# Re-staging the value, normalise and output-transpose steps of the FFN attention pipeline across the PE, ACT and DVE queues

A Trainium2 kernel in raw Bass, reviewed for correctness before it was run.

## The reference

~~~python
import numpy as np
import jax
import jax.numpy as jnp
def _softmax(x, axis=-1):
    return jax.nn.softmax(x, axis=axis)
def _gelu(x):
    return jax.nn.gelu(x, approximate=True)
def _silu(x):
    return jax.nn.silu(x)
def _sigmoid(x):
    return jax.nn.sigmoid(x)
def _layernorm(x, axis=-1, eps=1e-05):
    m = jnp.mean(x, axis=axis, keepdims=True)
    v = jnp.var(x, axis=axis, keepdims=True)
    return (x - m) / jnp.sqrt(v + eps)
def _scatter_add(tgt, idx, src, axis=0):
    return tgt.at[idx].add(src)
def _segment_sum(src, seg, n):
    return jax.ops.segment_sum(src, seg, n)
kernel_name = 'mk_xattn_ffn_d1_seqx_r8_f9d2fc'
def setup_inputs(seed: int=0):
    np.random.seed(seed)
    _w = jnp.asarray
    def _rec_inputs():
        import jax
        import jax.numpy as jnp
        _rk = jax.random.key(seed)
        x = 0.002226 + 0.9996 * jax.random.normal(jax.random.fold_in(_rk, 1), (64, 64, 128), jnp.float32)
        _lenS = 64 - jax.random.randint(jax.random.fold_in(_rk, 7), (64,), 0, max(1, 64 // 4) + 1, jnp.int32)
        _lenS2 = 64 - jax.random.randint(jax.random.fold_in(_rk, 8), (64,), 0, max(1, 64 // 4) + 1, jnp.int32)
        _ctx_1024P = jax.random.normal(jax.random.fold_in(_rk, 11), (64, 16, 128), jnp.float32)
        _ctx_1024c = jax.random.dirichlet(jax.random.fold_in(_rk, 511), 0.3 * jnp.ones((16,), jnp.float32), (64, 64))
        _ctx_1024t = jnp.einsum('bsk,bkd->bsd', _ctx_1024c, _ctx_1024P)
        _ctx_1024t = _ctx_1024t * jax.lax.rsqrt(jnp.mean(jnp.square(_ctx_1024t)) + 1e-12) * 0.953939
        ctx_1024 = -7.10856e-05 + 0.999911 * (_ctx_1024t + 0.3 * jax.random.normal(jax.random.fold_in(_rk, 611), (64, 64, 128), jnp.float32))
        return (x, ctx_1024)
    x, ctx_1024 = _rec_inputs()
    def _L0_xattn_setup():
        import jax, jax.numpy as jnp
        import numpy as np
        DIM = 128
        HEAD_DIM = 64
        NUM_HEADS = 8
        INNER = HEAD_DIM * NUM_HEADS
        ROT_DIM = HEAD_DIM
        ROPE_BASE = 10000.0
        EPS = 1e-05
        def layer_norm(x, g, b):
            mu = jnp.mean(x, axis=-1, keepdims=True)
            var = jnp.var(x, axis=-1, keepdims=True)
            return (x - mu) * jax.lax.rsqrt(var + EPS) * g + b
        def rope_rotate_k(k):
            n = k.shape[1]
            half = ROT_DIM // 2
            inv_freq = 1.0 / ROPE_BASE ** (jnp.arange(0, ROT_DIM, 2, dtype=jnp.float32) / ROT_DIM)
            theta = jnp.arange(n, dtype=jnp.float32)[:, None] * inv_freq[None, :]
            angles = jnp.concatenate([theta, theta], axis=-1)
            cos = jnp.cos(angles)[None, :, None, :].astype(k.dtype)
            sin = jnp.sin(angles)[None, :, None, :].astype(k.dtype)
            k_rope, k_pass = (k[..., :ROT_DIM], k[..., ROT_DIM:])
            neg_half = jnp.concatenate([-k_rope[..., half:], k_rope[..., :half]], axis=-1)
            k_rope = k_rope * cos + neg_half * sin
            return jnp.concatenate([k_rope, k_pass], axis=-1)
        key = jax.random.key(seed)
        ks = jax.random.split(key, 5)
        b, n, m = (8, 1024, 64)
        s = 1.0 / np.sqrt(DIM)
        return {'x': jax.random.normal(ks[0], (b, n, DIM), jnp.float32), 'latents': jax.random.normal(ks[1], (b, m, DIM), jnp.float32), 'gamma_x': jnp.ones((DIM,), jnp.float32), 'beta_x': jnp.zeros((DIM,), jnp.float32), 'gamma_l': jnp.ones((DIM,), jnp.float32), 'beta_l': jnp.zeros((DIM,), jnp.float32), 'Wq': jax.random.normal(ks[2], (DIM, INNER), jnp.float32) * s, 'Wkv': jax.random.normal(ks[3], (DIM, 2 * INNER), jnp.float32) * s, 'Wo': jax.random.normal(ks[4], (INNER, DIM), jnp.float32) * (1.0 / np.sqrt(INNER))}
    _L0_xattn_all = _L0_xattn_setup()
    _L0_xattn_in = {k: v for k, v in _L0_xattn_all.items() if k in ('gamma_x', 'beta_x', 'gamma_l', 'beta_l', 'Wq', 'Wkv', 'Wo')}
    del _L0_xattn_all
    def _L0_ffn_setup():
        import jax, jax.numpy as jnp
        import numpy as np
        B, S, H, NH, E, F = (4, 128, 128, 16, 8, 512)
        D = H // NH
        EPS = 1e-05
        def _layernorm(x, g, b):
            mu = jnp.mean(x, axis=-1, keepdims=True)
            var = jnp.var(x, axis=-1, keepdims=True)
            return (x - mu) * jax.lax.rsqrt(var + EPS) * g + b
        key = jax.random.key(seed)
        ks = jax.random.split(key, 16)
        s = 0.02
        return {'x': jax.random.normal(ks[0], (B, S, H), jnp.float32), 'ln1_g': jnp.ones((H,), jnp.float32), 'ln1_b': jnp.zeros((H,), jnp.float32), 'ln2_g': jnp.ones((H,), jnp.float32), 'ln2_b': jnp.zeros((H,), jnp.float32), 'wq': jax.random.normal(ks[1], (H, H), jnp.float32) * s, 'bq': jnp.zeros((H,), jnp.float32), 'wk': jax.random.normal(ks[2], (H, H), jnp.float32) * s, 'bk': jnp.zeros((H,), jnp.float32), 'wv': jax.random.normal(ks[3], (H, H), jnp.float32) * s, 'bv': jnp.zeros((H,), jnp.float32), 'wo': jax.random.normal(ks[4], (H, H), jnp.float32) * s, 'bo': jnp.zeros((H,), jnp.float32), 'gate_w': jax.random.normal(ks[5], (H, E), jnp.float32) * s, 'gate_b': jnp.zeros((E,), jnp.float32), 'w1': jax.random.normal(ks[6], (E, H, F), jnp.float32) * s, 'b1': jnp.zeros((E, F), jnp.float32), 'w2': jax.random.normal(ks[7], (E, F, H), jnp.float32) * s, 'b2': jnp.zeros((E, H), jnp.float32)}
    _L0_ffn_all = _L0_ffn_setup()
    _L0_ffn_in = {k: v for k, v in _L0_ffn_all.items() if k in ('ln1_g', 'ln1_b', 'ln2_g', 'ln2_b', 'wq', 'bq', 'wk', 'bk', 'wv', 'bv', 'wo', 'bo', 'gate_w', 'gate_b', 'w1', 'b1', 'w2', 'b2')}
    del _L0_ffn_all
    return {'x': x, 'ctx_1024': ctx_1024, 'L0_xattn_gamma_x': _L0_xattn_in['gamma_x'], 'L0_xattn_beta_x': _L0_xattn_in['beta_x'], 'L0_xattn_gamma_l': _L0_xattn_in['gamma_l'], 'L0_xattn_beta_l': _L0_xattn_in['beta_l'], 'L0_xattn_Wq': _L0_xattn_in['Wq'], 'L0_xattn_Wkv': _L0_xattn_in['Wkv'], 'L0_xattn_Wo': _L0_xattn_in['Wo'], 'L0_ffn_ln1_g': _L0_ffn_in['ln1_g'], 'L0_ffn_ln1_b': _L0_ffn_in['ln1_b'], 'L0_ffn_ln2_g': _L0_ffn_in['ln2_g'], 'L0_ffn_ln2_b': _L0_ffn_in['ln2_b'], 'L0_ffn_wq': _L0_ffn_in['wq'], 'L0_ffn_bq': _L0_ffn_in['bq'], 'L0_ffn_wk': _L0_ffn_in['wk'], 'L0_ffn_bk': _L0_ffn_in['bk'], 'L0_ffn_wv': _L0_ffn_in['wv'], 'L0_ffn_bv': _L0_ffn_in['bv'], 'L0_ffn_wo': _L0_ffn_in['wo'], 'L0_ffn_bo': _L0_ffn_in['bo'], 'L0_ffn_gate_w': _L0_ffn_in['gate_w'], 'L0_ffn_gate_b': _L0_ffn_in['gate_b'], 'L0_ffn_w1': _L0_ffn_in['w1'], 'L0_ffn_b1': _L0_ffn_in['b1'], 'L0_ffn_w2': _L0_ffn_in['w2'], 'L0_ffn_b2': _L0_ffn_in['b2']}
def reference(x, ctx_1024, L0_xattn_gamma_x, L0_xattn_beta_x, L0_xattn_gamma_l, L0_xattn_beta_l, L0_xattn_Wq, L0_xattn_Wkv, L0_xattn_Wo, L0_ffn_ln1_g, L0_ffn_ln1_b, L0_ffn_ln2_g, L0_ffn_ln2_b, L0_ffn_wq, L0_ffn_bq, L0_ffn_wk, L0_ffn_bk, L0_ffn_wv, L0_ffn_bv, L0_ffn_wo, L0_ffn_bo, L0_ffn_gate_w, L0_ffn_gate_b, L0_ffn_w1, L0_ffn_b1, L0_ffn_w2, L0_ffn_b2):
    import jax
    import jax.numpy as jnp
    def _L0_xattn_ref(x, latents, gamma_x, beta_x, gamma_l, beta_l, Wq, Wkv, Wo):
        import jax, jax.numpy as jnp
        import numpy as np
        DIM = 128
        HEAD_DIM = 64
        NUM_HEADS = 8
        INNER = HEAD_DIM * NUM_HEADS
        ROT_DIM = HEAD_DIM
        ROPE_BASE = 10000.0
        EPS = 1e-05
        def layer_norm(x, g, b):
            mu = jnp.mean(x, axis=-1, keepdims=True)
            var = jnp.var(x, axis=-1, keepdims=True)
            return (x - mu) * jax.lax.rsqrt(var + EPS) * g + b
        def rope_rotate_k(k):
            n = k.shape[1]
            half = ROT_DIM // 2
            inv_freq = 1.0 / ROPE_BASE ** (jnp.arange(0, ROT_DIM, 2, dtype=jnp.float32) / ROT_DIM)
            theta = jnp.arange(n, dtype=jnp.float32)[:, None] * inv_freq[None, :]
            angles = jnp.concatenate([theta, theta], axis=-1)
            cos = jnp.cos(angles)[None, :, None, :].astype(k.dtype)
            sin = jnp.sin(angles)[None, :, None, :].astype(k.dtype)
            k_rope, k_pass = (k[..., :ROT_DIM], k[..., ROT_DIM:])
            neg_half = jnp.concatenate([-k_rope[..., half:], k_rope[..., :half]], axis=-1)
            k_rope = k_rope * cos + neg_half * sin
            return jnp.concatenate([k_rope, k_pass], axis=-1)
        b, n, _ = x.shape
        m = latents.shape[1]
        h, d = (NUM_HEADS, HEAD_DIM)
        scale = d ** (-0.5)
        xn = layer_norm(x, gamma_x, beta_x)
        ln = layer_norm(latents, gamma_l, beta_l)
        q = (ln @ Wq).reshape(b, m, h, d)
        kv_x = xn @ Wkv
        k_x, v_x = (kv_x[..., :INNER], kv_x[..., INNER:])
        kv_l = ln @ Wkv
        k_l, v_l = (kv_l[..., :INNER], kv_l[..., INNER:])
        k_x = k_x.reshape(b, n, h, d)
        v_x = v_x.reshape(b, n, h, d)
        k_x = rope_rotate_k(k_x)
        q = jnp.transpose(q, (0, 2, 1, 3)) * scale
        k_x = jnp.transpose(k_x, (0, 2, 1, 3))
        v_x = jnp.transpose(v_x, (0, 2, 1, 3))
        k_l = jnp.transpose(k_l.reshape(b, m, h, d), (0, 2, 1, 3))
        v_l = jnp.transpose(v_l.reshape(b, m, h, d), (0, 2, 1, 3))
        k = jnp.concatenate([k_x, k_l], axis=2)
        v = jnp.concatenate([v_x, v_l], axis=2)
        sim = jnp.einsum('bhid,bhjd->bhij', q, k)
        attn = jax.nn.softmax(sim, axis=-1)
        out = jnp.einsum('bhij,bhjd->bhid', attn, v)
        out = jnp.transpose(out, (0, 2, 1, 3)).reshape(b, m, INNER)
        return out @ Wo
    def _L0_ffn_ref(x, ln1_g, ln1_b, ln2_g, ln2_b, wq, bq, wk, bk, wv, bv, wo, bo, gate_w, gate_b, w1, b1, w2, b2):
        import jax, jax.numpy as jnp
        import numpy as np
        B, S, H, NH, E, F = (4, 128, 128, 16, 8, 512)
        D = H // NH
        EPS = 1e-05
        def _layernorm(x, g, b):
            mu = jnp.mean(x, axis=-1, keepdims=True)
            var = jnp.var(x, axis=-1, keepdims=True)
            return (x - mu) * jax.lax.rsqrt(var + EPS) * g + b
        b, s, h = x.shape
        hn = _layernorm(x, ln1_g, ln1_b)
        q = (hn @ wq + bq).reshape(b, s, NH, D).transpose(0, 2, 1, 3)
        k = (hn @ wk + bk).reshape(b, s, NH, D).transpose(0, 2, 1, 3)
        v = (hn @ wv + bv).reshape(b, s, NH, D).transpose(0, 2, 1, 3)
        scores = jnp.einsum('bhqd,bhkd->bhqk', q, k) / jnp.sqrt(jnp.float32(D))
        attn = jax.nn.softmax(scores, axis=-1)
        o = jnp.einsum('bhqk,bhkd->bhqd', attn, v)
        o = o.transpose(0, 2, 1, 3).reshape(b, s, h)
        x = x + (o @ wo + bo)
        hn2 = _layernorm(x, ln2_g, ln2_b).reshape(-1, h)
        logits = hn2 @ gate_w + gate_b
        idx = jnp.argmax(logits, axis=-1)
        mid = jax.nn.relu(jnp.einsum('th,ehf->etf', hn2, w1) + b1[:, None, :])
        y = jnp.einsum('etf,efh->eth', mid, w2) + b2[:, None, :]
        moe = y[idx, jnp.arange(hn2.shape[0])]
        return x + moe.reshape(b, s, h)
    x = x + _L0_xattn_ref(ctx_1024, _layernorm(x, axis=-1), L0_xattn_gamma_x, L0_xattn_beta_x, L0_xattn_gamma_l, L0_xattn_beta_l, L0_xattn_Wq, L0_xattn_Wkv, L0_xattn_Wo)
    x = x + _L0_ffn_ref(_layernorm(x, axis=-1), L0_ffn_ln1_g, L0_ffn_ln1_b, L0_ffn_ln2_g, L0_ffn_ln2_b, L0_ffn_wq, L0_ffn_bq, L0_ffn_wk, L0_ffn_bk, L0_ffn_wv, L0_ffn_bv, L0_ffn_wo, L0_ffn_bo, L0_ffn_gate_w, L0_ffn_gate_b, L0_ffn_w1, L0_ffn_b1, L0_ffn_w2, L0_ffn_b2)
    return x
_drawn_inputs = setup_inputs
def setup_inputs(seed=0):
    import zlib
    import numpy as np
    out = dict(_drawn_inputs(seed))
    spreads = {'L0_xattn_gamma_x': (1.0, 0.2),
     'L0_xattn_beta_x': (0.0, 0.1),
     'L0_xattn_gamma_l': (1.0, 0.2),
     'L0_xattn_beta_l': (0.0, 0.1),
     'L0_ffn_ln1_g': (1.0, 0.6),
     'L0_ffn_ln1_b': (0.0, 0.8),
     'L0_ffn_ln2_g': (1.0, 0.2),
     'L0_ffn_ln2_b': (0.0, 0.406),
     'L0_ffn_bq': (0.0, 0.8),
     'L0_ffn_bk': (0.0, 0.8),
     'L0_ffn_bv': (0.0, 0.464),
     'L0_ffn_bo': (0.0, 0.1),
     'L0_ffn_gate_b': (0.0, 0.1),
     'L0_ffn_b1': (0.0, 0.542),
     'L0_ffn_b2': (0.0, 0.1)}
    factors = {'L0_ffn_wq': 8.0, 'L0_ffn_wk': 8.0, 'L0_ffn_wv': 4.866, 'L0_ffn_wo': 3.183}
    for name, (base, spread) in spreads.items():
        noise = np.random.default_rng([zlib.crc32(name.encode()), seed]).standard_normal(out[name].shape)
        drawn = base * np.exp(spread * noise) if base else spread * noise
        out[name] = jnp.asarray(drawn.astype(out[name].dtype))
    for name, factor in factors.items():
        out[name] = (out[name] * factor).astype(out[name].dtype)
    return out
~~~

## The kernel before

This version passed the check below.

Parts that the change does not touch are left out, as marked.

~~~python
from contextlib import ExitStack
import numpy as np
import concourse.bass as bass
from concourse import mybir
F32 = mybir.dt.float32
I32 = mybir.dt.int32
U32 = mybir.dt.uint32
ALU = mybir.AluOpType
ACT = mybir.ActivationFunctionType
AX = mybir.AxisListType
P = 128
B, S, D = 64, 64, 128
XH, XD = 8, 64
PAIRS = XH // 2
FH, FD = 16, 8
QUADS = 4
E, F = 8, 512
FC = F // P
EPS = 1e-5
TILES = B // 2
GB = 4
GROUPS = B // GB
UN = 8
ITER = B // UN
N = B * S
BLOCKS = N // P + E - 1
ROW = 2 * D + 1
NOWHERE = float(1 << 20)
VW = 34
C_ID, C_COS, C_SIN, C_TRI, C_HH = 0, 128, 192, 256, 384
C_E8, C_BLK, C_TOK, C_LNM, C_LNA = 388, 396, 396 + BLOCKS, 397 + BLOCKS, 398 + BLOCKS
C_W = 399 + BLOCKS
R_GX, R_BX, R_GL, R_BL, R_BO, R_G2, R_B2, R_GATE, R_MB2 = 0, 1, 2, 3, 4, 5, 6, 7, 8
R_N = 8 + E
K_G1, K_B1, K_BQ, K_BK, K_BV0, K_BV1, K_G2, K_B2, K_MB1 = range(9)
K_N = K_MB1 + E * FC
# ... lines 37 to 54 left out
def build(nc, kv_rows, x_tiles, consts, rows, cols, proj_w, xo_w, ffn_w, moe_w1, moe_w2, out):
    with ExitStack() as ctx:
        def sb(name, shape, dt=F32):
            return ctx.enter_context(nc.sbuf_tensor(name, shape, dt))
        def psum(name):
            return ctx.enter_context(nc.psum_tensor(name, [P, 512], F32))
        def sem(name):
            return ctx.enter_context(nc.semaphore(name))
# ... lines 63 to 93 left out
        pr = [sb(f"pr{i}", [P, 512]) for i in range(2)]
        prT = [sb(f"prT{i}", [P, 512]) for i in range(2)]
        nmax = [sb(f"nmax{i}", [P, 8]) for i in range(2)]
        esum = [sb(f"esum{i}", [P, 8]) for i in range(2)]
# ... lines 98 to 102 left out
        kT = [sb(f"kT{i}", [P, GB * S]) for i in range(2)]
        vb = [sb(f"vb{i}", [P, GB * QUADS * VW]) for i in range(2)]
        df = kvn
        on = [sb(f"on{i}", [P, S]) for i in range(2)]
# ... lines 107 to 131 left out
        NR = 6
# ... lines 133 to 139 left out
        sorted_rows = nc.dram_tensor("sorted_rows", [BLOCKS * P, ROW], F32).ap()
# ... lines 141 to 187 left out
        def apart(eng):
            eng.nop(nofuse=True)
        def pipeline(eng, slot, first=1):
            for i in range(-1, first):
# ... lines 192 to 221 left out
        f_pT_done = sem("f_pT_done")
        f_o_psum = sem("f_o_psum")
        f_rec = sem("f_rec")
        f_on = sem("f_on")
# ... lines 226 to 283 left out
        def _(sp):
# ... lines 285 to 303 left out
            for n in range(BLOCKS):
                sp.dma_start(sorted_rows[n * P:(n + 1) * P, :], fillb[:]).then_inc(filled, 16)
            with sp.Fori(3, GROUPS // 2) as i:
                for par in range(2):
                    load_kv(2 * i + par, par)
# ... lines 309 to 321 left out
        def _(pool):
            pool.memset(negh[:], -0.5).then_inc(ones_set, 1)
            pool.memset(ones128[:], 1.0).then_inc(ones128_set, 1)
            for i in range(2):
                for p in range(PAIRS):
                    pool.memset(qbd[i][p][:], 0.0)
                pool.memset(vb[i][:], 0.0).then_inc(zeros_set, 1)
            n_set = 2
            for i in range(2):
                v = vb[i].rearrange("p (n w) -> p n w", w=VW)
                for h in range(2):
                    pool.wait_ge(zeros_set, n_set)
# ... lines 334 to 376 left out
            def slot(i, j):
                s, g, jj = UN * i + j, 2 * i + j // GB, j % GB
                if jj == 0 and valid(g + 2, GROUPS):
                    ln_scale(g + 2, j // GB)
                if valid(s, B):
                    normalise(s, j % 2)
                if valid(g + 1, GROUPS):
                    rope_add(GB * (g + 1) + jj, g + 1, (j // GB + 1) % 2, jj)
                if jj == 2 and valid(g + 2, GROUPS):
                    ln_affine(g + 2, j // GB)
            pipeline(pool, slot)
# ... lines 388 to 419 left out
            def slot2(i, j):
                s, g, jj, par = UN * i + j, 2 * i + j // GB, j % GB, j // GB
                if jj == 0 and valid(g + 2, GROUPS):
                    a_scale(g + 2, par)
                if jj == 2 and valid(g + 2, GROUPS):
                    a_bias(g + 2)
                if j % 2 == 1 and valid(t_of(i, j, 5), TILES):
# ... lines 427 to 433 left out
            pool.iota(tokf, pattern=[[P, TILES]], base=0, channel_multiplier=1,
                      allow_small_or_imprecise_dtypes=True).then_inc(tok_set, 1)
            pool.wait_ge(tok_set, 1)
            pool.wait_ge(filled, 16 * BLOCKS)
# ... lines 438 to 454 left out
        def _(act):
# ... lines 456 to 481 left out
            def u_copy(s, i, j):
                act.wait_ge(u_psum, s + 1)
                t = s // 2 if isinstance(s, int) else (UN // 2) * i + (j - 1) // 2
                if j % 2 == 1:
                    wait(act, o_psum, t - 1)
# ... lines 487 to 492 left out
                wait(act, kxr_psum, GB * (g - 1))
                act.activation(kvT[par][:], bX[:], ACT.Copy).then_inc(kvT_ready, 1)
            def slot(i, j):
                s, g, jj = UN * i + j, 2 * i + j // GB, j % GB
                if valid(s, B):
                    exps(s, j % 2)
                if valid(g + 1, GROUPS):
                    queries(GB * (g + 1) + jj, g + 1, (j // GB + 1) % 2, jj)
                if valid(s - 1, B):
                    u_copy(s - 1, i, j)
                if jj == 3 and valid(g + 2, GROUPS):
                    kvT_copy(g + 2, j // GB)
            pipeline(act, slot)
            act.wait_ge(ffn_in, 32)
            def hnT_copy(g, par):
                act.wait_ge(hT_psum, g + 1)
                wait(act, v_psum, g - 1)
                act.activation(hnT[par], bk[4][:, 0:2 * P], ACT.Identity, scale=colv[:, K_G1:K_G1 + 1],
                               bias=colv[:, K_B1:K_B1 + 1]).then_inc(hnT_ready, 1)
            def v_copy(g, par):
                act.wait_ge(v_psum, g + 1)
                wait(act, f_o_psum, GB * (g - 1))
                src = bk[6][:, 0:2 * P].rearrange("p (c a w) -> p c a w", c=2, w=32)
                dst = vb[par].rearrange("p (c b a w) -> p c b a w", c=2, b=2, w=VW)
                for b in range(2):
                    for h in range(2):
                        last = act.activation(dst[64 * h:64 * h + 64, :, b, :, 16 * h:16 * h + 16],
                                              src[64 * b:64 * b + 64, :, :, 16 * h:16 * h + 16], ACT.Copy)
                last.then_inc(v_done, 1)
            def f_exps(s, q):
                act.wait_ge(f_sub, s + 1)
                wait(act, f_pT_psum, s - 1)
                act.activation(pr[q][:], df[q][:], ACT.Exp, scale=float(FD) ** -0.5).then_inc(f_exp, 1)
            def f_pT(s, q):
                act.wait_ge(f_pT_psum, s + 1)
                wait(act, f_o_psum, s - 1)
                act.activation(prT[q][:], bk[2][:], ACT.Copy).then_inc(f_pT_done, 1)
            def oT_copy(s, i, j):
                act.wait_ge(f_onT_psum, s + 1)
                jb = (j - 3) % 4
                if jb % 2 == 0:
                    wait(act, f_wo_psum, t_of(i, j, 3) - 1)
                for h in range(2):
                    last = act.activation(oT[jb // 2][64 * h:64 * h + 64, S * (jb % 2):S * (jb % 2) + S],
                                          bk[3][0:64, 256 + 64 * h:256 + 64 * h + 64], ACT.Identity,
                                          bias=colv[0:64, K_BV0 + h:K_BV0 + h + 1])
                last.then_inc(f_oT_done, 1)
            def gT_copy(t, q):
                act.wait_ge(gT_psum, t + 1)
                wait(act, lg_psum, t - 1)
                act.activation(gT[q][:], bk[7][:, 256:384], ACT.Identity, scale=colv[:, K_G2:K_G2 + 1],
                               bias=colv[:, K_B2:K_B2 + 1]).then_inc(gT_done, 1)
            def slot2(i, j):
                s, g, jj, par = UN * i + j, 2 * i + j // GB, j % GB, j // GB
                if valid(s - 2, B):
                    f_pT(s - 2, j % 2)
                if valid(s - 3, B):
                    oT_copy(s - 3, i, j)
                if valid(s, B):
                    f_exps(s, j % 2)
                if jj == 1 and valid(g + 1, GROUPS):
                    v_copy(g + 1, (par + 1) % 2)
                if jj == 3 and valid(g + 2, GROUPS):
                    hnT_copy(g + 2, par)
                if j % 2 == 1 and valid(t_of(i, j, 7), TILES):
                    gT_copy(t_of(i, j, 7), ((j - 7) // 2) % 2)
            pipeline(act, slot2, first=2)
            act.wait_ge(eid_ready, 1)
            def mid_copy(n, q):
                act.wait_ge(m_1_psum, n + 1)
                wait(act, m_T_psum, n - 1)
                act.activation(mid[q][:], bk[1 + q][:], ACT.Copy).then_inc(m_mid, 1)
            def relu_half(n, q):
                e = expert(act, n)
                act.wait_ge(m_T_psum, n + 1)
                wait(act, m_2_psum, n - 1)
                for c in (0, 1):
                    last = act.activation(mT[q][:, c * P:(c + 1) * P], bk[3][:, c * P:(c + 1) * P], ACT.Relu,
                                          bias=colv[:, bass.ds(e * FC + (K_MB1 + c), 1)])
                last.then_inc(m_T_act, 1)
            def slot3(n, q):
                if valid(n - 1, BLOCKS):
                    relu_half(n - 1, 1 - q)
                if valid(n, BLOCKS):
                    mid_copy(n, q)
            blocks_pipeline(act, slot3)
        @block.vector
        def _(dve):
            dve.wait_ge(consts_in, 16)
            def ln_stats(g, par):
                dve.wait_ge(kv_in[par], 16 * (half_up(g) + 1))
                wait(dve, mv_ready, g)
                for b in range(GB):
                    last = dve.bn_stats(st6[:, 6 * b:6 * b + 6], group(kvraw[par], b))
                last.then_inc(stats_own, 1)
                dve.wait_ge(stats_own, g + 1)
                wait(dve, sc_ready, g - 1)
                apart(dve)
                for b in range(GB):
                    last = dve.bn_aggr(mv[par][:, 2 * b:2 * b + 2], st6[:, 6 * b:6 * b + 6])
                last.then_inc(mv_ready, 1)
            def half_up(g):
                return g // 2 if isinstance(g, int) else g_half[0]
            g_half = [None]
            def ln_apply(g, par):
                dve.wait_ge(sc_ready, g + 1)
                wait(dve, kvT_psum, g - 1)
                wait(dve, kvu_ready, g - 1)
                for b in range(GB):
                    last = dve.tensor_scalar(group(kvn[par], b), group(kvraw[par], b), mv[par][:, 2 * b:2 * b + 1],
                                             sc[par][:, b:b + 1], ALU.subtract, ALU.mult)
                last.then_inc(z_ready, 1)
            def kvu_copy(g, par):
                dve.wait_ge(kvn_ready, g + 1)
                wait(dve, u_psum, GB * (g - 1))
                dve.tensor_copy(kvu[par][:], kvn[par][:]).then_inc(kvu_ready, 1)
            def row_max(s, q):
                dve.wait_ge(s_psum, s + 1)
                wait(dve, exp_done, s - 1)
                dve.tensor_reduce(nmax[q][:, 0:PAIRS], bS[q][:].rearrange("p (a k) -> p a k", a=PAIRS), AX.X,
                                  ALU.max, negate=True).then_inc(max_done, 1)
            def pT_copy(s, q):
                dve.wait_ge(pT_psum, s + 1)
                wait(dve, u_psum, s - 1)
                dve.tensor_copy(prT[q][:], bPT[:]).then_inc(pT_done, 1)
            def rope(n, p):
                dve.wait_ge(kxr_psum, n + 1)
# ... lines 620 to 636 left out
            def slot(i, j):
# ... lines 638 to 641 left out
                if valid(s - 1, B):
                    pT_copy(s - 1, (j - 1) % 2)
                if jj == 0 and valid(g, GROUPS):
                    kvu_copy(g, par)
                if jj == 0 and valid(g + 2, GROUPS):
                    ln_stats(g + 2, par)
                if jj == 1 and valid(g + 2, GROUPS):
                    ln_apply(g + 2, par)
                if valid(s, B):
                    recip(s, j % 2)
                if valid(g + 1, GROUPS):
                    rope(GB * (g + 1) + jj, jj)
                if j % 2 == 1 and valid(t_of(i, j, 3), TILES):
# ... lines 655 to 657 left out
            dve.wait_ge(x1_done, TILES)
            dve.wait_ge(z_ready, GROUPS)
            def a_stats(g, par):
                wait(dve, a_mv, g)
# ... lines 662 to 691 left out
            def f_row_max(s, q):
                dve.wait_ge(f_s_psum, s + 1)
                sv = bS[q][:].rearrange("p (a k) -> p a k", a=8)
                wait(dve, f_sub, s - 1)
                dve.tensor_reduce(nmax[q][:], sv, AX.X, ALU.max, negate=True).then_inc(f_max, 1)
                dve.wait_ge(f_max, s + 1)
                wait(dve, f_exp, s - 1)
                dve.tensor_tensor(df[q].rearrange("p (a k) -> p a k", a=8), sv,
                                  nmax[q].rearrange("p (a k) -> p a k", k=1).to_broadcast([P, 8, S]),
                                  ALU.add).then_inc(f_sub, 1)
            def f_norm(s, q):
                dve.wait_ge(f_o_psum, s + 1)
                wait(dve, f_on, s - 1)
                ov = bk[3][:, 0:QUADS * VW].rearrange("p (a w) -> p a w", w=VW)
                rv = rsum[q].rearrange("p (a two) -> p a two", two=2)
                dve.reciprocal(rv, ov[:, :, 32:34]).then_inc(f_rec, 1)
                dve.wait_ge(f_rec, s + 1)
                wait(dve, f_onT_psum, s - 1)
                for h in range(2):
                    pp = slice(64 * h, 64 * h + 64)
                    last = dve.tensor_tensor(
                        on[q][pp, :].rearrange("p (a b d) -> p a b d", a=QUADS, b=2),
                        ov[pp, :, 0:32].rearrange("p a (b h d) -> p a b h d", b=2, h=2)[:, :, :, h, :],
                        rsum[q][pp, :].rearrange("p (a b d) -> p a b d", a=QUADS, d=1)
                        .to_broadcast([64, QUADS, 2, FD]), ALU.mult)
                last.then_inc(f_on, 1)
            def xf_add(t):
                dve.wait_ge(f_wo_psum, t + 1)
                if isinstance(t, int):
                    dve.wait_ge(a_res, t // 2 + 1)
                else:
                    dve.wait_ge(a_res, a_need[0])
                xv = payx(t, 1)[:, 0, :]
                dve.tensor_tensor(xv, bk[7][:, 0:D], xv, ALU.add).then_inc(xf_done, 1)
            a_need = [None]
            def b_stats(t, par):
                dve.wait_ge(xf_done, t + 1)
                wait(dve, b_mv, t)
                apart(dve)
                dve.bn_stats(st6t[:], payx(t, 1)[:, 0, :]).then_inc(b_own, 1)
                dve.wait_ge(b_own, t + 1)
                wait(dve, b_sc, t - 1)
                wait(dve, b_z, t - 1)
                apart(dve)
                dve.bn_aggr(mvt[par][:], st6t[:]).then_inc(b_mv, 1)
            def b_apply(t, par):
                dve.wait_ge(b_sc, t + 1)
                wait(dve, gT_psum, t - 1)
                wait(dve, b_g, t - 1)
                dve.tensor_scalar(hz[par][:], payx(t, 1)[:, 0, :], mvt[par][:, 0:1], sct[par][:, 0:1],
                                  ALU.subtract, ALU.mult).then_inc(b_z, 1)
            def lg_copy(t):
                dve.wait_ge(lg_psum, t + 1)
                dve.tensor_tensor(lg[:, bass.ts(t, E)], bk[7][:, 128:128 + E],
                                  rowb[:, R_GATE * D:R_GATE * D + E], ALU.add).then_inc(lg_done, 1)
            def slot2(i, j):
                s, g, jj, par = UN * i + j, 2 * i + j // GB, j % GB, j // GB
                if valid(s, B):
                    f_row_max(s, j % 2)
                if j % 2 == 0 and valid(t_of(i, j, 6), TILES):
                    b_apply(t_of(i, j, 6), ((j - 6) // 2) % 2)
                if j % 2 == 0 and valid(t_of(i, j, 8), TILES):
                    lg_copy(t_of(i, j, 8))
                if j % 2 == 1 and valid(t_of(i, j, 5), TILES):
                    t = t_of(i, j, 5)
                    a_need[0] = 2 * i + (j - 5) // 4 + 1
                    xf_add(t)
                if valid(s - 2, B):
                    f_norm(s - 2, j % 2)
                if jj == 0 and valid(g + 1, GROUPS):
                    qk_copy(g + 1, (par + 1) % 2)
                if j % 2 == 1 and valid(t_of(i, j, 5), TILES):
                    b_stats(t_of(i, j, 5), ((j - 5) // 2) % 2)
                if jj == 0 and valid(g + 2, GROUPS):
                    a_stats(g + 2, par)
                if jj == 2 and valid(g + 2, GROUPS):
                    a_apply(g + 2, par)
            pipeline(dve, slot2, first=2)
            steps = [0]
            def step(ins):
                steps[0] += 1
                ins.then_inc(route, 1)
                dve.wait_ge(route, steps[0])
            def te(t):
                return t.rearrange("p (t e) -> p t e", e=E)
            def over_e(t):
                return t.rearrange("p (t e) -> p t e", e=1).to_broadcast([P, TILES, E])
            def over_t(t):
                return t.rearrange("p (t e) -> p t e", t=1).to_broadcast([P, TILES, E])
            dve.wait_ge(lg_done, TILES)
            step(dve.tensor_reduce(rmx[:], te(lg[:]), AX.X, ALU.max))
            step(dve.tensor_tensor(te(ra), te(lg[:]), over_e(rmx[:]), ALU.is_ge))
            step(dve.tensor_tensor(te(rb), te(ra), over_t(cst[:, C_E8:C_E8 + E]), ALU.mult))
            step(dve.tensor_reduce(rmx[:], te(rb), AX.X, ALU.min))
            dve.tensor_tensor(te(oh[:]), over_t(cst[:, C_E8:C_E8 + E]), over_e(rmx[:]),
                              ALU.is_equal).then_inc(oh_ready, 1)
            dve.wait_ge(cnt_psum, 1)
            step(dve.tensor_copy(rcnt, bk[1][:, 0:TILES * E]))
            step(dve.tensor_copy(rpre, bk[0][:, 0:TILES * E]))
            src, dst, k = rcnt, ra, 1
            while k < TILES:
                dve.tensor_copy(dst[:, 0:k * E], src[:, 0:k * E])
                step(dve.tensor_tensor(dst[:, k * E:], src[:, k * E:], src[:, 0:(TILES - k) * E], ALU.add))
                src, dst, k = dst, (rb if dst is ra else ra), 2 * k
            total = src[:, (TILES - 1) * E:TILES * E]
            step(dve.tensor_scalar(sm8[0][:], total, float(P - 1), None, ALU.add))
            step(dve.tensor_copy(i8[0][:], sm8[0][:]))
            step(dve.tensor_scalar(i8[1][:], i8[0][:], 7, None, ALU.arith_shift_right))
            step(dve.tensor_copy(sm8[1][:], i8[1][:]))
            a, b, k = sm8[1], sm8[2], 1
            while k < E:
                dve.tensor_copy(b[:, 0:k], a[:, 0:k])
                step(dve.tensor_tensor(b[:, k:E], a[:, k:E], a[:, 0:E - k], ALU.add))
                a, b, k = b, (sm8[3] if b is sm8[2] else sm8[2]), 2 * k
            step(dve.tensor_tensor(sm8[4][:], a[:], sm8[1][:], ALU.subtract))
            step(dve.tensor_scalar(sm8[5][:], sm8[4][:], float(P), None, ALU.mult))
            step(dve.tensor_tensor(dst, src, rcnt, ALU.subtract))
            step(dve.tensor_tensor(rpre, rpre, dst, ALU.add))
            step(dve.tensor_tensor(te(rpre), te(rpre), over_t(sm8[5][:]), ALU.add))
            step(dve.tensor_tensor(rpre, rpre, oh[:], ALU.mult))
            step(dve.tensor_reduce(posf[:], te(rpre), AX.X, ALU.add))
            dve.tensor_copy(pos[:], posf[:]).then_inc(pos_ready, 1)
            step(dve.tensor_tensor(cmpb.rearrange("p (n e) -> p n e", e=E),
                                   sm8[4].rearrange("p (n e) -> p n e", n=1).to_broadcast([P, BLOCKS, E]),
                                   cst[:, C_BLK:C_BLK + BLOCKS].rearrange("p (n e) -> p n e", e=1)
# ... lines 817 to 832 left out
            def result(n, q, r, e):
# ... lines 834 to 837 left out
                dve.wait_ge(m_yb, n + 1)
                sent = n // 2 if isinstance(n, int) else n_half[0]
                wait(dve, out_sent[q], 16 * sent)
                dve.tensor_copy(ids[q][:], hr[r][:, 2 * D:ROW]).then_inc(m_ids, 1)
                dve.tensor_tensor(ys[q], yb[q], hr[r][:, D:2 * D], ALU.add).then_inc(m_y, 1)
            n_half = [None]
            def slot3(n, k):
                e1 = expert(dve, n - 1) if valid(n - 1, BLOCKS) else None
                e2 = expert(dve, n - 2) if valid(n - 2, BLOCKS) else None
                if valid(n - 2, BLOCKS):
                    result(n - 2, k % 2, (k - 2) % NR, e2)
# ... lines 849 to 861 left out
        def _(pe):
# ... lines 863 to 868 left out
            for h in range(2):
                for p in range(PAIRS):
                    last = pe.matmul(bk[1 + h][:, p * D:(p + 1) * D], wvT[64 * h:64 * h + 64, p * P:(p + 1) * P],
                                     xo[64 * h:64 * h + 64, p * D:(p + 1) * D], start=True, stop=True)
                last.then_inc(wvo_ready, 1)
            pe.wait_ge(wvo_copied, 2)
# ... lines 875 to 880 left out
            def project(n, g, par, p):
# ... lines 882 to 886 left out
                w = slice(p * P, (p + 1) * P)
                pe.matmul(bQ[:, 0:half], wq[:, w], kv[:, :, S:2 * S], start=True, stop=True)
                pe.matmul(bQ[:, half:2 * half], wk[:, w], kv[:, :, S:2 * S], start=True, stop=True).then_inc(qkl_psum, 1)
                wait(pe, rope_mul, n)
                pe.matmul(bK[:, 0:half], wk[:, w], kv[:, :, 0:S], start=True, stop=True)
                pe.matmul(bK[:, half:2 * half], wks[:, w], kv[:, :, 0:S], start=True, stop=True).then_inc(kxr_psum, 1)
            def scores(s, g, par, b, q):
                if b == 0:
# ... lines 895 to 897 left out
                for p in range(PAIRS):
                    last = pe.matmul(bS[q][:, p * P:(p + 1) * P], qbd[par][p][:, b * P:(b + 1) * P],
                                     kk[par][p][:, b * P:(b + 1) * P], start=True, stop=True)
                last.then_inc(s_psum, 1)
            def p_transposes(s, q):
# ... lines 903 to 907 left out
            def values(s, g, par, b, q):
                pe.wait_ge(pT_done, s + 1)
                pe.wait_ge(kvu_ready, g + 1)
                wait(pe, u_done, s)
                pe.matmul(bU[:], group(kvu[par], b), prT[q][:], start=True, stop=True).then_inc(u_psum, 1)
            def outputs(t, q):
                pe.wait_ge(u_done, 2 * t + 2)
# ... lines 915 to 920 left out
            def slot(i, j):
                s, g, jj, par = UN * i + j, 2 * i + j // GB, j % GB, j // GB
                if valid(s, B):
                    scores(s, g, par, jj, j % 2)
                if valid(s - 1, B):
                    p_transposes(s - 1, (j - 1) % 2)
                if valid(g + 1, GROUPS):
                    project(GB * (g + 1) + jj, g + 1, (par + 1) % 2, jj)
                if valid(s - 1, B):
                    gp = g if jj else g - 1
                    values(s - 1, gp, par if jj else (par + 1) % 2, (jj - 1) % GB, (j - 1) % 2)
                if j % 2 == 1 and valid(t_of(i, j, 3), TILES):
                    outputs(t_of(i, j, 3), ((j - 3) // 2) % 2)
                if jj == 3 and valid(g + 2, GROUPS):
                    kv_transposes(g + 2, par)
            pipeline(pe, slot)
            pe.wait_ge(ffn_in, 32)
            pe.wait_ge(x1_done, TILES)
            pe.wait_ge(u_done, B)
            pe.wait_ge(zeros_set, 6)
            def h_transposes(g, par):
                pe.wait_ge(a_z, 2 * g + 2)
                wait(pe, hnT_ready, g)
                for b in range(2):
                    last = pe.transpose(bk[4][:, b * P:(b + 1) * P], h2z[par][:, b * D:(b + 1) * D], ident)
                last.then_inc(hT_psum, 1)
            def qk(g, par):
                pe.wait_ge(hnT_ready, g + 1)
                wait(pe, qk_done, g)
                pe.matmul(bk[5][:, 0:GB * S], fwq, hnT[par], start=True, stop=True)
                pe.matmul(bk[5][:, GB * S:2 * GB * S], fwk, hnT[par], start=True, stop=True).then_inc(qk_psum, 1)
            def v(g, par):
                wait(pe, v_done, g)
                for b in range(2):
                    last = pe.matmul(bk[6][:, b * P:(b + 1) * P], hnT[par][:, b * P:(b + 1) * P], fwv,
                                     start=True, stop=True)
                last.then_inc(v_psum, 1)
            def f_scores_wait(s, g, b):
                if b == 0:
                    pe.wait_ge(qk_done, g + 1)
                wait(pe, f_sub, s - 1)
            def f_scores_quad(s, par, b, q, a):
                if a:
                    pe.wait_ge(f_quad, (QUADS - 1) * s + a)
                pp = slice(32 * a, 32 * a + 32)
                for k in range(2):
                    last = pe.matmul(bS[q][:, (2 * a + k) * S:(2 * a + k + 1) * S],
                                     qm[par][pp, (2 * b + k) * P:(2 * b + k + 1) * P],
                                     kT[par][pp, b * S:(b + 1) * S], start=True, stop=True)
                last.then_inc(f_quad if a < QUADS - 1 else f_s_psum, 1)
            def f_transposes_wait(s):
                pe.wait_ge(f_exp, s + 1)
                wait(pe, f_pT_done, s)
            def f_transpose(s, q, a):
                last = pe.transpose(bk[2][:, a * P:(a + 1) * P], pr[q][:, a * P:(a + 1) * P], ident)
                if a == QUADS - 1:
                    last.then_inc(f_pT_psum, 1)
            def f_values(s, g, par, b, q):
                pe.wait_ge(f_pT_done, s + 1)
                pe.wait_ge(v_done, g + 1)
                wait(pe, f_on, s)
                wait(pe, f_oT_done, s)
                for a in range(QUADS):
                    n = b * QUADS + a
                    last = pe.matmul(bk[3][:, a * VW:(a + 1) * VW], prT[q][:, a * P:(a + 1) * P],
                                     vb[par][:, n * VW:(n + 1) * VW], start=True, stop=True)
                last.then_inc(f_o_psum, 1)
            def on_transpose(s, q):
                pe.wait_ge(f_on, s + 1)
                wait(pe, f_oT_done, s)
                apart(pe)
                pe.transpose(bk[3][0:64, 256:384], on[q][:], ident).then_inc(f_onT_psum, 1)
            def wo(t, q):
                pe.wait_ge(f_oT_done, 2 * t + 2)
                wait(pe, xf_done, t)
                wait(pe, lg_done, t - 1)
                pe.matmul(bk[7][:, 0:D], oT[q][:], fwo, start=True, stop=True).then_inc(f_wo_psum, 1)
            def g_transpose(t, q):
                pe.wait_ge(b_z, t + 1)
                if valid(t + 1, TILES):
                    pe.wait_ge(xf_done, t + 2)
                else:
                    pe.wait_ge(lg_done, t)
                wait(pe, gT_done, t)
                pe.transpose(bk[7][:, 256:384], hz[q][:], ident).then_inc(gT_psum, 1)
            def gate(t, q):
                pe.wait_ge(gT_done, t + 1)
                wait(pe, lg_done, t)
                pe.matmul(bk[7][:, 128:128 + E], gT[q][:], gatew, start=True, stop=True).then_inc(lg_psum, 1)
            def slot2(i, j):
                s, g, jj, par = UN * i + j, 2 * i + j // GB, j % GB, j // GB
                if valid(s, B):
                    f_scores_wait(s, g, jj)
                for a in range(QUADS):
                    if valid(s, B):
                        f_scores_quad(s, par, jj, j % 2, a)
                    if a == 0 and valid(s - 2, B):
                        f_transposes_wait(s - 2)
                    if valid(s - 2, B):
                        f_transpose(s - 2, j % 2, a)
                if valid(s - 3, B):
                    on_transpose(s - 3, (j - 3) % 2)
                if jj == 0 and valid(g + 1, GROUPS):
                    qk(g + 1, (par + 1) % 2)
                if jj == 1 and valid(g + 1, GROUPS):
                    v(g + 1, (par + 1) % 2)
                if j % 2 == 1 and valid(t_of(i, j, 5), TILES):
                    wo(t_of(i, j, 5), ((j - 5) // 2) % 2)
                if jj == 3 and valid(g + 2, GROUPS):
                    h_transposes(g + 2, par)
                if j % 2 == 0 and valid(t_of(i, j, 8), TILES):
                    gate(t_of(i, j, 8), ((j - 8) // 2) % 2)
                if valid(s - 2, B):
                    old = jj < 2
                    f_values(s - 2, g - 1 if old else g, (par + old) % 2, (jj - 2) % GB, j % 2)
                if j % 2 == 1 and valid(t_of(i, j, 7), TILES):
                    g_transpose(t_of(i, j, 7), ((j - 7) // 2) % 2)
            pipeline(pe, slot2, first=2)
            pe.wait_ge(oh_ready, 1)
            pe.matmul(bk[0][:, 0:TILES * E], cst[:, C_TRI:C_TRI + P], oh[:], start=True, stop=True)
            pe.wait_ge(ones128_set, 1)
            pe.matmul(bk[1][:, 0:TILES * E], ones128[:], oh[:], start=True, stop=True).then_inc(cnt_psum, 1)
            pe.wait_ge(moe_in, 32)
            pe.wait_ge(eid_ready, 1)
            def rows_transpose(n, r):
                pe.wait_ge(hr_in[r], 16 * turn(n))
                wait(pe, m_hT, n)
                pe.transpose(bk[0][:, 0:P], hr[r][:, 0:D], ident).then_inc(m_hT_psum, 1)
            def turn(n):
                return n // NR + 1 if isinstance(n, int) else n_turn[0]
            n_turn = [None]
            def layer1(n, q, e):
                pe.wait_ge(m_hT, n + 1)
                wait(pe, m_mid, n - 1)
                pe.matmul(bk[1 + q][:], hT[q], w1s[:, bass.ds(e * F, F)], start=True, stop=True).then_inc(m_1_psum, 1)
            def mid_transposes(n, q):
                pe.wait_ge(m_mid, n + 1)
                wait(pe, m_T_act, n)
                wait(pe, m_T_dve, n)
                for c in range(FC):
                    last = pe.transpose(bk[3 + c // 2][:, (c % 2) * P:(c % 2 + 1) * P], mid[q][:, c * P:(c + 1) * P], ident)
                last.then_inc(m_T_psum, 1)
            def layer2(n, q, e):
                pe.wait_ge(m_T_act, n + 1)
                pe.wait_ge(m_T_dve, n + 1)
                wait(pe, m_yb, n - 1)
                for c in range(FC):
                    last = pe.matmul(bk[5 + q][:, 0:D], mT[q][:, c * P:(c + 1) * P],
                                     w2s[:, bass.ds(e * (FC * D) + c * D, D)], start=(c == 0), stop=(c == FC - 1))
                last.then_inc(m_2_psum, 1)
            def slot3(n, k):
                e0 = expert(pe, n) if valid(n, BLOCKS) else None
                e1 = expert(pe, n - 1) if valid(n - 1, BLOCKS) else None
                if valid(n + 1, BLOCKS):
                    rows_transpose(n + 1, (k + 1) % NR)
                if valid(n - 1, BLOCKS):
                    mid_transposes(n - 1, (k - 1) % 2)
                if valid(n, BLOCKS):
                    layer1(n, k % 2, e0)
                if valid(n - 1, BLOCKS):
                    layer2(n - 1, (k - 1) % 2, e1)
            for n in range(-2, NR):
                slot3(n, n % NR)
            with pe.Fori(1, (BLOCKS - 1) // NR) as i:
                for k in range(NR):
                    n_turn[0] = i + (k + 1) // NR + 1
                    slot3(NR * i + k, k)
            for n in range(NR * ((BLOCKS - 1) // NR), BLOCKS + 4):
                slot3(n, n % NR)
def kernel(x, ctx_1024, L0_xattn_gamma_x, L0_xattn_beta_x, L0_xattn_gamma_l, L0_xattn_beta_l, L0_xattn_Wq,
           L0_xattn_Wkv, L0_xattn_Wo, L0_ffn_ln1_g, L0_ffn_ln1_b, L0_ffn_ln2_g, L0_ffn_ln2_b, L0_ffn_wq, L0_ffn_bq,
           L0_ffn_wk, L0_ffn_bk, L0_ffn_wv, L0_ffn_bv, L0_ffn_wo, L0_ffn_bo, L0_ffn_gate_w, L0_ffn_gate_b,
           L0_ffn_w1, L0_ffn_b1, L0_ffn_w2, L0_ffn_b2):
    import concourse.bacc as bacc
# ... lines 1095 to 1120 left out
    args = {k: nc.dram_tensor(k, v.shape, F32, kind="ExternalInput").ap() for k, v in arrays.items()}
    out = nc.dram_tensor("out", [N, D], F32, kind="ExternalOutput").ap()
# ... lines 1123 to 1126 left out
~~~

## The change

The second pipeline (the self-attention of the FFN block) delays the value matmuls by one slot, from `s - 2` to `s - 3`. It interleaves them with the score quads and probability transposes, so that PE has work while each quad waits for the one before it. The normalise step moves to the head of the DVE slot. The `on` transpose and its ACT copy move to the tail of their slots, and the projection of V and its copy move from `jj == 1` to `jj == 2` to match the later last use of `vb`.

~~~diff
--- before.py
+++ after.py
@@ -545,18 +545,18 @@
             def slot2(i, j):
                 s, g, jj, par = UN * i + j, 2 * i + j // GB, j % GB, j // GB
                 if valid(s - 2, B):
                     f_pT(s - 2, j % 2)
-                if valid(s - 3, B):
-                    oT_copy(s - 3, i, j)
                 if valid(s, B):
                     f_exps(s, j % 2)
-                if jj == 1 and valid(g + 1, GROUPS):
-                    v_copy(g + 1, (par + 1) % 2)
                 if jj == 3 and valid(g + 2, GROUPS):
                     hnT_copy(g + 2, par)
                 if j % 2 == 1 and valid(t_of(i, j, 7), TILES):
                     gT_copy(t_of(i, j, 7), ((j - 7) // 2) % 2)
+                if valid(s - 3, B):
+                    oT_copy(s - 3, i, j)
+                if jj == 2 and valid(g + 1, GROUPS):
+                    v_copy(g + 1, (par + 1) % 2)
             pipeline(act, slot2, first=2)
             act.wait_ge(eid_ready, 1)
             def mid_copy(n, q):
                 act.wait_ge(m_1_psum, n + 1)
@@ -745,8 +745,10 @@
                 dve.tensor_tensor(lg[:, bass.ts(t, E)], bk[7][:, 128:128 + E],
                                   rowb[:, R_GATE * D:R_GATE * D + E], ALU.add).then_inc(lg_done, 1)
             def slot2(i, j):
                 s, g, jj, par = UN * i + j, 2 * i + j // GB, j % GB, j // GB
+                if valid(s - 3, B):
+                    f_norm(s - 3, (j - 3) % 2)
                 if valid(s, B):
                     f_row_max(s, j % 2)
                 if j % 2 == 0 and valid(t_of(i, j, 6), TILES):
                     b_apply(t_of(i, j, 6), ((j - 6) // 2) % 2)
@@ -755,10 +757,8 @@
                 if j % 2 == 1 and valid(t_of(i, j, 5), TILES):
                     t = t_of(i, j, 5)
                     a_need[0] = 2 * i + (j - 5) // 4 + 1
                     xf_add(t)
-                if valid(s - 2, B):
-                    f_norm(s - 2, j % 2)
                 if jj == 0 and valid(g + 1, GROUPS):
                     qk_copy(g + 1, (par + 1) % 2)
                 if j % 2 == 1 and valid(t_of(i, j, 5), TILES):
                     b_stats(t_of(i, j, 5), ((j - 5) // 2) % 2)
@@ -974,18 +974,19 @@
             def f_transpose(s, q, a):
                 last = pe.transpose(bk[2][:, a * P:(a + 1) * P], pr[q][:, a * P:(a + 1) * P], ident)
                 if a == QUADS - 1:
                     last.then_inc(f_pT_psum, 1)
-            def f_values(s, g, par, b, q):
+            def f_values_wait(s, g):
                 pe.wait_ge(f_pT_done, s + 1)
                 pe.wait_ge(v_done, g + 1)
                 wait(pe, f_on, s)
                 wait(pe, f_oT_done, s)
-                for a in range(QUADS):
-                    n = b * QUADS + a
-                    last = pe.matmul(bk[3][:, a * VW:(a + 1) * VW], prT[q][:, a * P:(a + 1) * P],
-                                     vb[par][:, n * VW:(n + 1) * VW], start=True, stop=True)
-                last.then_inc(f_o_psum, 1)
+            def f_values(s, par, b, q, a):
+                n = b * QUADS + a
+                last = pe.matmul(bk[3][:, a * VW:(a + 1) * VW], prT[q][:, a * P:(a + 1) * P],
+                                 vb[par][:, n * VW:(n + 1) * VW], start=True, stop=True)
+                if a == QUADS - 1:
+                    last.then_inc(f_o_psum, 1)
             def on_transpose(s, q):
                 pe.wait_ge(f_on, s + 1)
                 wait(pe, f_oT_done, s)
                 apart(pe)
@@ -1010,32 +1011,34 @@
             def slot2(i, j):
                 s, g, jj, par = UN * i + j, 2 * i + j // GB, j % GB, j // GB
                 if valid(s, B):
                     f_scores_wait(s, g, jj)
+                old = jj < 3
                 for a in range(QUADS):
                     if valid(s, B):
                         f_scores_quad(s, par, jj, j % 2, a)
                     if a == 0 and valid(s - 2, B):
                         f_transposes_wait(s - 2)
                     if valid(s - 2, B):
                         f_transpose(s - 2, j % 2, a)
-                if valid(s - 3, B):
-                    on_transpose(s - 3, (j - 3) % 2)
+                    if a == 0 and valid(s - 3, B):
+                        f_values_wait(s - 3, g - 1 if old else g)
+                    if valid(s - 3, B):
+                        f_values(s - 3, (par + old) % 2, (jj - 3) % GB, (j - 3) % 2, a)
                 if jj == 0 and valid(g + 1, GROUPS):
                     qk(g + 1, (par + 1) % 2)
-                if jj == 1 and valid(g + 1, GROUPS):
+                if jj == 2 and valid(g + 1, GROUPS):
                     v(g + 1, (par + 1) % 2)
                 if j % 2 == 1 and valid(t_of(i, j, 5), TILES):
                     wo(t_of(i, j, 5), ((j - 5) // 2) % 2)
                 if jj == 3 and valid(g + 2, GROUPS):
                     h_transposes(g + 2, par)
                 if j % 2 == 0 and valid(t_of(i, j, 8), TILES):
                     gate(t_of(i, j, 8), ((j - 8) // 2) % 2)
-                if valid(s - 2, B):
-                    old = jj < 2
-                    f_values(s - 2, g - 1 if old else g, (par + old) % 2, (jj - 2) % GB, j % 2)
                 if j % 2 == 1 and valid(t_of(i, j, 7), TILES):
                     g_transpose(t_of(i, j, 7), ((j - 7) // 2) % 2)
+                if valid(s - 3, B):
+                    on_transpose(s - 3, (j - 3) % 2)
             pipeline(pe, slot2, first=2)
             pe.wait_ge(oh_ready, 1)
             pe.matmul(bk[0][:, 0:TILES * E], cst[:, C_TRI:C_TRI + P], oh[:], start=True, stop=True)
             pe.wait_ge(ones128_set, 1)
~~~

## The check

The check is the build for the chip, then a run in the instruction-level simulator with its race detector on. The run must end, and the outputs must be finite and agree with the reference within bounds. The ways it can end:

A. it passes
B. a data race: two accesses to the same memory (SBUF, PSUM or DRAM) that nothing orders, a PSUM bank conflict among them
C. a semaphore race: a wait that different increments can meet, or an increment or clear that is not ordered with a wait and can change what the wait sees
D. deadlock or hang: instructions wait on each other for ever, whether the build finds the cycle, the simulator stops, or the run times out
E. NaN or inf turns up in an output or on the way
F. wrong values: finite, but they differ from the reference by more than the check allows
G. a read of memory that was never written or still holds another tile's data, or an access out of bounds
H. the build refuses the kernel: no space, an operand or instruction that the hardware rules do not allow, or a check of the builder such as low-precision accumulation
I. the chip stops the program with an error

## The review, before the run

Notation: in slot s, PE now runs scores(s), transposes(s-2) and values(s-3) interleaved. It then runs qk, v, wo, h_transposes, gate and g_transpose, and last on_transpose(s-3).

**Bank `bk[3]` (highest risk).** `f_values` and `on_transpose` write it; DVE `f_norm` and ACT `oT_copy` read it.
- values(s-3) waits `wait(pe, f_on, s)` and `wait(pe, f_oT_done, s)` with s-3. That means f_norm(s-4) and oT_copy(s-4) have finished.
- f_norm(s-3) waits for `f_o_psum` >= s-2, raised only at `a == QUADS - 1`. The Trainium skill's PSUM page says matmuls complete in program order, so the three earlier quads have landed too.
- on_transpose(s-3) waits for `f_on` >= s-2, and oT_copy(s-3) for `f_onT_psum` >= s-2. No two engines share the bank.

**`prT`.** f_pT(s-2) waits for `f_o_psum` >= s-3, so values(s-4), the last reader of that parity, is done. values(s-3) waits for `f_pT_done` >= s-2. Two buffers still suffice.

**`bk[2]` and `pr`.** transposes(s-2) wait for `f_pT_done` >= s-2. f_exps(s) waits for `f_pT_psum` >= s-1. Both are explicit and unchanged.

**`vb` and `bk[6]`.** v_copy(g+1) overwrites the buffer of group g-1, whose last reader is values(4g-1), now in slot 4g+2. v_copy waits for `f_o_psum` >= 4g and now runs at `jj == 2`, which is that slot; on PE the values precede `v`. Left at `jj == 1`, the copy would have waited on a later PE slot. First use of group g+1 is values(4g+4) in slot 4g+7, behind `v_done` >= g+2.

**`hnT`.** hnT_copy(g+2) at `jj == 3` waits for `v_psum` >= g+1, hence for v(g). The v(g+1) one slot earlier uses the other parity.

**`on`, `rsum`, `oT`.** f_norm(s') waits for `f_onT_psum` >= s'-1 and `f_on` >= s'-1. oT_copy(2t) waits for `f_wo_psum` >= t-1. wo(t) waits for `f_oT_done` >= 2t+2, met in ACT slot 2t+4, one before wo's slot.

**`bk[7]`.** wo, gate and g_transpose keep their order. In slot 2t+7, g_transpose(t) still waits for xf_add(t+1), covering the DVE read. gate(t) waits for gT_copy(t).

**Indices.**
- `old = jj < 3` with `(jj - 3) % GB`: at s=3 it gives group 0, b 0, parity 0. At s=4 it gives g-1=0, b 1, parity (1+1)%2=0. At s=64 it gives group 15, b 1, parity 1.
- The `(j - 3) % 2` parities agree on DVE and PE.
- The last values and on_transpose fall in slot 66. The tail already reaches gate(31) in slot 70.

**Deadlock (least trusted place: `f_values_wait` between score quads 0 and 1).**
- It needs oT_copy(s-4) at the end of ACT slot s-1. That needs on_transpose(s-4) at the end of PE slot s-1, then f_norm(s-4) at the head of DVE slot s-1, then values(s-4) in PE slot s-1.
- ACT slot s-1 also needs row_max(s-1), h_transposes, g_transpose and v, all in PE or DVE slot s-1. Nothing points to PE slot s.
- Inside one slot, g_transpose needs xf_add, which DVE reaches after f_norm and row_max. Both are fed by the earlier PE block. on_transpose needs f_norm. ACT takes gT_copy before oT_copy, and PE makes them in that order.
- No cycle remains.

**Score quads.** The `f_quad` wait of 3s+a is unchanged. The interleaved matmuls write banks 2 and 3, not the score bank.

**Semaphores.** Each one touched has a single incrementing engine, and each count stays one per s or g.

**Hand-over to MoE.** DVE waits for `lg_done` >= 32, so gate(31), which follows every moved PE instruction. oT_copy(63) in ACT slot 66 precedes gT_copy(31) in slot 69, which gate(31) needs.

**Numerics.** Operands and operations are the same. Every value matmul has `start=True, stop=True` on disjoint columns, so the bank-wide clear of written-bits harms nothing.

The hidden part includes the body of `pipeline` and any aliases among buffers.

Chances: A 0.88, B 0.04, C 0.01, D 0.03, E 0.005, F 0.01, G 0.005, H 0.015, I 0.005.
Forecast: A

## The result

The version passed the check.

## An earlier try

An earlier version of this change deadlocked:

~~~text
DeadlockException: Deadlock detected!
simulate(): machine quiescent with 47 timeline(s) still parked — deadlock:
  core 0 I-137: parked on SemWait { wait: SyncWait { sync_type: semaphore, id: 190, ant_name: Some("sorted_out"), wait_mode: sem_ge_imm, wait_value: Some(512), wait_reg: None }, receive_overhead_ns: 0 }
  core 0 I-1667: parked on SemWait { wait: SyncWait { sync_type: semaphore, id: 163, ant_name: Some("f_o_psum"), wait_mode: sem_ge_imm, wait_value: Some(4), wait_reg: None }, receive_overhead_ns: 8 }
  core 0 I-1668: parked on DeviceAcquire { device: Engine { engine: Activation, component: WAIT_STAGE }, role: OTHER, parts: DeviceParts { mask: 65535, mode: 0 } }
  core 0 I-1669: parked on DeviceAcquire { device: Engine { engine: Activation, component: WAIT_STAGE }, role: OTHER, parts: DeviceParts { mask: 65535, mode: 0 } }
  core 0 I-1670: parked on DeviceAcquire { device: Engine { engine: Activation, component: WAIT_STAGE }, role: OTHER, parts: DeviceParts { mask: 65535, mode: 0 } }
  core 0 I-1672: parked on DeviceAcquire { device: Engine { engine: Activation, component: WAIT_STAGE }, role: OTHER, parts: DeviceParts { mask: 65535, mode: 0 } }
[cut]
~~~

From that version to this one:

~~~diff
--- before.py
+++ after.py
@@ -542,26 +542,26 @@
                 wait(act, lg_psum, t - 1)
                 act.activation(gT[q][:], bk[7][:, 256:384], ACT.Identity, scale=colv[:, K_G2:K_G2 + 1],
                                bias=colv[:, K_B2:K_B2 + 1]).then_inc(gT_done, 1)
             def slot2(i, j):
                 s, g, jj, par = UN * i + j, 2 * i + j // GB, j % GB, j // GB
                 if valid(s - 2, B):
                     f_pT(s - 2, j % 2)
                 if valid(s, B):
                     f_exps(s, j % 2)
-                if jj == 1 and valid(g + 1, GROUPS):
-                    v_copy(g + 1, (par + 1) % 2)
                 if jj == 3 and valid(g + 2, GROUPS):
                     hnT_copy(g + 2, par)
                 if j % 2 == 1 and valid(t_of(i, j, 7), TILES):
                     gT_copy(t_of(i, j, 7), ((j - 7) // 2) % 2)
                 if valid(s - 3, B):
                     oT_copy(s - 3, i, j)
+                if jj == 2 and valid(g + 1, GROUPS):
+                    v_copy(g + 1, (par + 1) % 2)
             pipeline(act, slot2, first=2)
             act.wait_ge(eid_ready, 1)
             def mid_copy(n, q):
                 act.wait_ge(m_1_psum, n + 1)
                 wait(act, m_T_psum, n - 1)
                 act.activation(mid[q][:], bk[1 + q][:], ACT.Copy).then_inc(m_mid, 1)
             def relu_half(n, q):
                 e = expert(act, n)
                 act.wait_ge(m_T_psum, n + 1)
@@ -1020,19 +1020,19 @@
                         f_transposes_wait(s - 2)
                     if valid(s - 2, B):
                         f_transpose(s - 2, j % 2, a)
                     if a == 0 and valid(s - 3, B):
                         f_values_wait(s - 3, g - 1 if old else g)
                     if valid(s - 3, B):
                         f_values(s - 3, (par + old) % 2, (jj - 3) % GB, (j - 3) % 2, a)
                 if jj == 0 and valid(g + 1, GROUPS):
                     qk(g + 1, (par + 1) % 2)
-                if jj == 1 and valid(g + 1, GROUPS):
+                if jj == 2 and valid(g + 1, GROUPS):
                     v(g + 1, (par + 1) % 2)
                 if j % 2 == 1 and valid(t_of(i, j, 5), TILES):
                     wo(t_of(i, j, 5), ((j - 5) // 2) % 2)
                 if jj == 3 and valid(g + 2, GROUPS):
                     h_transposes(g + 2, par)
                 if j % 2 == 0 and valid(t_of(i, j, 8), TILES):
                     gate(t_of(i, j, 8), ((j - 8) // 2) % 2)
                 if j % 2 == 1 and valid(t_of(i, j, 7), TILES):
                     g_transpose(t_of(i, j, 7), ((j - 7) // 2) % 2)
~~~

## Which parts matter

Each of these was run through the same check:

- the change without its part at lines 549 to 554 (from `if valid(s - 3, B):`) of the kernel before: failed with a data race ("RaceCondition: Single-core race (core 0) / WRITE(vb0) without proper synchronization with prior op WRITE(vb0) which is Activation instruction #533, but this WRITE is only synchronized with Activation instructions through #532. / Prior Instruction I-1619 : ACT Activation wait:S[v_psum]>=1 out=[dt.float32@vb0_set:[[544, 64], [272, 2], [34, 4], [1, 16]]] in=[dt.float32@bank6_set:[[512, 64], [32, 8], [1, 16]], 0, 1, 0] func=ActivationFunctionType.Copy ")
- the change without its part at lines 1021 to 1038 (from `if valid(s - 3, B):`) of the kernel before: was refused by the build ("IndexError: list index out of range /   line 1040, in _: pipeline(pe, slot2, first=2) /   line 193, in pipeline: slot(i, j)")

## Why

**The loop between PE and ACT.** This is the place that could hang, and the earlier try shows how.
- There, ACT's `slot2` placed `v_copy` at `jj == 1`, ahead of `oT_copy`.
- In slot 5, g is 1 and jj is 1, so ACT reached `v_copy(2)`. Its `wait(act, f_o_psum, GB * (g - 1))` asks for 4, which is `f_values(3)`. PE issues that in slot 6.
- On PE, `f_values_wait(3)` comes first and has `wait(pe, f_oT_done, s)` with 3, so it needs `oT_copy(2)`. In ACT's code order that copy stood behind `v_copy(2)` in slot 5. Each waited for the other.
- The trace fits: an instruction parked on `f_o_psum` with `wait_value: Some(4)`, and others parked at the Activation `WAIT_STAGE` after it. The PE side of the trace is cut, so that half is read from the code.

**Why the final order holds.**
- `v_copy(2)` is now last in ACT slot 6. `oT_copy(2)` was issued a slot earlier, so PE's `f_values(3)` can go.
- `oT_copy(3)` also precedes `v_copy(2)` now. It waits for `on_transpose(3)`, which comes after `f_norm(3)`, which comes after `f_values(3)`. The `f_o_psum` wait is therefore already implied by then.
- `v(2)` is issued on PE before `on_transpose(3)`, so `v_psum` is not stuck behind ACT either.

**`vb`.** `v_copy(g+1)` reuses the buffer of group g-1. The wait on `f_o_psum` for 4g covers `f_values(4g-1)`, that buffer's last reader.

One run kept lines 549 to 554. By their numbers these hold the old `oT_copy` and `v_copy` calls, with the unchanged `f_exps` between them, so each `oT_copy` and each group's `v_copy` was issued twice. The result was a race of two writes to `vb0`. The prior write is a copy with `wait:S[v_psum]>=1`; the later one is not printed. Duplicate copies of one group have the same waits, and no reader's semaphore stands between them. If the later write is the second copy, as the code suggests, two ACT writes to the same buffer are not ordered by the queue alone in the detector's eyes; the removal is half of the move.

**`bk[3]`.** PE writes it, DVE and ACT read it. `f_values_wait` has `wait(pe, f_on, s)` and `wait(pe, f_oT_done, s)`, so the bank's previous readers are done. `on_transpose` waits for `f_on` of its own s, after `f_norm` has read. `oT_copy` waits for `f_onT_psum`. Dropping the `f_oT_done` wait from `f_values_wait` would let values write columns 0 to 135 of the bank while ACT still reads columns 256 to 383 of it, a bank conflict (not run).

**`prT`.** `f_pT(s-2)` waits until `f_values(s-4)` is done, the last reader of that parity. Two buffers are still enough one slot later.

**Indices.** With `s - 3`, `old` must be `jj < 3`. At jj = 2 the value block is number 3 of group g-1; the old `jj < 2` would have taken group g's buffer (not run).

The other run kept lines 1021 to 1038, hence the old five-argument call to `f_values` against the new signature. Both signatures take five arguments, but from the second on their meanings shift, so the fourth, `(jj - 2) % GB`, becomes `q` and indexes `prT`, which has two entries. The build's `IndexError` fits that. It says nothing about timing.

**Not settled.** The last step changed three things at once: the slot of `v`, the slot of `v_copy`, and its place after `oT_copy`. Read from the code, either ACT edit alone breaks the cycle found above, and moving PE's `v` is not needed for it. None of these was run alone. The bodies of `wait` and `pipeline` are left out, so the counts assume that `wait` takes its third argument as the threshold.

## On a chip

The simulator pass leaves open whether the four value matmuls, now spread between score quads and transposes, are all in PSUM when the single `f_o_psum` increment on the last one fires. The Trainium skill's page "PSUM — Partial Sum Buffer" says matmuls start and complete in program order, which supports it. Whether the new staging is faster on a chip rests on nothing shown.

## The review in hindsight

The forecast was right. The deciding step was the deadlock walk, which named `f_values_wait` between quads 0 and 1 as the least trusted place and traced it to `oT_copy(s-4)` at the end of ACT slot s-1. Read from the code, the earlier try hung on that edge; the PE side of its trace is cut.

The `vb` step also found the critical position: "Left at `jj == 1`, the copy would have waited on a later PE slot." That is true but stops short. Waiting for a later PE slot closed a cycle in the earlier try only because `oT_copy` stood behind `v_copy` on ACT and PE needed that `oT_copy` first. The review never compared the two ACT orders.

There is a small gap in the walk itself. Its list "row_max(s-1), h_transposes, g_transpose and v" leaves out the `f_o_psum` wait of `v_copy`, the very wait that parked in the earlier try. The `vb` paragraph closes it, since the values come in the same PE slot.

## What to carry to other kernels

When a stage of a software pipeline is delayed by one slot, recount every wait on its semaphore in the other queues, because a threshold that was met one slot earlier may now point to a later slot. Such a wait becomes a deadlock if the in-order queue holds behind it an instruction that the delayed stage needs, so list what stands behind each wait. When a call is moved, remove the old call as well: the run that kept the old copy call here was reported as a race of two writes to one buffer.
